# A change to a kernel

A Trainium2 kernel in Tile for eight cores. Each change is traced through the code before it is run; then its result is given, and at the end why.

## The inputs

From the reference program:

~~~python
kernel_name = 'mk_sandwich_d1_jaxref_r4_6f7050'
~~~

The reference program's inputs, by name, type and shape, before any split over the cores:

~~~text
L0_attn_x: bfloat16 [2, 2048, 256]
L0_attn_w_qkv: bfloat16 [256, 768]
L0_attn_w_proj: bfloat16 [256, 256]
L0_attn_q_gamma: bfloat16 [16]
L0_attn_q_beta: bfloat16 [16]
L0_attn_k_gamma: bfloat16 [16]
L0_attn_k_beta: bfloat16 [16]
L0_ffn_router_w: bfloat16 [8, 256]
L0_ffn_experts_bias: bfloat16 [8]
L0_ffn_w1: bfloat16 [8, 256, 512]
L0_ffn_w3: bfloat16 [8, 256, 512]
L0_ffn_w2: bfloat16 [8, 512, 256]
L0_ffn_sw1: bfloat16 [1, 256, 512]
L0_ffn_sw3: bfloat16 [1, 256, 512]
L0_ffn_sw2: bfloat16 [1, 512, 256]
~~~

## The kernel

This version passes the check below.

~~~python
import concourse.bass as bass
import concourse.tile as tile
from concourse import mybir
from concourse.masks import make_identity
from collections import defaultdict
from contextlib import ExitStack
F32 = mybir.dt.float32
BF = mybir.dt.bfloat16
HF = mybir.dt.float16
U32 = mybir.dt.uint32
I32 = mybir.dt.int32
ALU = mybir.AluOpType
ACTF = mybir.ActivationFunctionType
AX = mybir.AxisListType
ET = mybir.EngineType
EPS = 1e-5
P = 128
NB = 4
NT = 16
H = 16
D = 16
C = 256
E = 9
HID = 512
RSQRT_MAGIC = float(0x5F3759DF)
SAFE = 80.0
def input_shard_spec():
    return {"L0_attn_x": ("core_a", None, None)}
def kernel(tc, ins, outs):
    nc = tc.nc
    out = outs[0]
    x = ins["L0_attn_x"]
    V, S, G, PE, SY = nc.vector, nc.scalar, nc.gpsimd, nc.tensor, nc.sync
    with ExitStack() as ctx:
        const = ctx.enter_context(tc.sbuf_pool(name="const", bufs=1))
        work = ctx.enter_context(tc.sbuf_pool(name="work", bufs=2))
        small = ctx.enter_context(tc.sbuf_pool(name="small", bufs=4))
        ptp = ctx.enter_context(tc.sbuf_pool(name="ptp", bufs=4))
        pss = ctx.enter_context(tc.psum_pool(name="pss", bufs=2))
        psa = ctx.enter_context(tc.psum_pool(name="psa", bufs=1))
        psx = ctx.enter_context(tc.psum_pool(name="psx", bufs=3))
        pid = SY.partition_id()
        gq = const.tile([P, D], BF, name="gq")
        bq = const.tile([P, D], BF, name="bq")
        gk = const.tile([P, D], BF, name="gk")
        wqkv = const.tile([P, 2, 768], BF, name="wqkv")
        S.dma_start(out=wqkv[:], in_=ins["L0_attn_w_qkv"][:, :].rearrange("(c p) n -> p c n", p=P))
        S.dma_start(out=gq[:], in_=ins["L0_attn_q_gamma"][:].partition_broadcast(P))
        S.dma_start(out=bq[:], in_=ins["L0_attn_q_beta"][:].partition_broadcast(P))
        S.dma_start(out=gk[:], in_=ins["L0_attn_k_gamma"][:].partition_broadcast(P))
        xt = []
        for j in range(4):
            t = const.tile([P, 4, C], BF, name=f"x{j}")
            off = ((pid + j) % 4) * 512
            SY.dma_start(out=t[:], in_=x[0, bass.ds(off, 512), :].rearrange("(p n) d -> p n d", n=4))
            xt.append(t)
        ident = const.tile([P, P], BF, name="ident")
        make_identity(nc, ident[:])
        identh = const.tile([P, P], HF, name="identh")
        V.tensor_copy(identh[:], ident[:])
        KT = const.tile([P, 4, 2048], HF, name="KT")
        QT = const.tile([P, 4, 512], HF, name="QT")
        VA = const.tile([P, NT, H, D + 1], HF, name="VA")
        shift = const.tile([P, NB, H], HF, name="shift")
        kaug = [const.tile([P, H, 32], HF, name=f"kaug{i}") for i in range(4)]
        qaug = const.tile([P, H, 32], HF, name="qaug")
        nhalf = const.tile([P, 1], F32, name="nhalf")
        G.memset(nhalf[:], -0.5)
        for t in kaug + [qaug]:
            G.memset(t[:].bitcast(U32), 0)
        for t in kaug:
            G.memset(t[:, :, D], 1.0)
        G.memset(VA[:, :, :, D], 1.0)
        iota8 = const.tile([P, 8], F32, name="iota8")
        G.iota(iota8[:], [[1, 8]], base=0, channel_multiplier=0, allow_small_or_imprecise_dtypes=True)
        ebias = const.tile([P, 8], BF, name="ebias")
        rw = const.tile([8, C], BF, name="rw")
        rwT = const.tile([P, 2, 8], HF, name="rwT")
        wp = const.tile([P, 2, C], BF, name="wp")
        w1 = const.tile([P, E, 2, HID], BF, name="w1")
        w3 = const.tile([P, E, 2, HID], BF, name="w3")
        w2 = const.tile([P, E, 4, C], BF, name="w2")
        SY.dma_start(out=wp[:], in_=ins["L0_attn_w_proj"][:, :].rearrange("(c p) n -> p c n", p=P))
        SY.dma_start(out=ebias[:], in_=ins["L0_ffn_experts_bias"][:].partition_broadcast(P))
        SY.dma_start(out=rw[:], in_=ins["L0_ffn_router_w"][:, :])
        for e in [8] + list(range(8)):
            if e == 8:
                a, b, c = ins["L0_ffn_sw1"][0, :, :], ins["L0_ffn_sw3"][0, :, :], ins["L0_ffn_sw2"][0, :, :]
            else:
                a, b, c = ins["L0_ffn_w1"][e, :, :], ins["L0_ffn_w3"][e, :, :], ins["L0_ffn_w2"][e, :, :]
            SY.dma_start(out=w1[:, e], in_=a.rearrange("(c p) h -> p c h", p=P))
            SY.dma_start(out=w3[:, e], in_=b.rearrange("(c p) h -> p c h", p=P))
            SY.dma_start(out=w2[:, e], in_=c.rearrange("(k p) d -> p k d", p=P))
        wc = const.tile([P, 2, 768], HF, name="wc")
        def centre(lo):
            src = wqkv[:, :, lo:lo + 256].rearrange("p c (h d) -> p c h d", d=D)
            mw = small.tile([P, 2, H], F32, name="mw")
            V.tensor_reduce(mw[:], src, AX.X, ALU.add)
            for c in range(2):
                V.scalar_tensor_tensor(wc[:, c, lo:lo + 256].rearrange("p (h d) -> p h d", d=D),
                                       mw[:, c].unsqueeze(2).broadcast_to([P, H, D]), -1.0 / D, src[:, c],
                                       ALU.mult, ALU.add)
        qa = const.tile([P, D], F32, name="qa")
        qb = const.tile([P, D], F32, name="qb")
        flag = const.tile([P, 1], I32, name="flag")
        def q_affine():
            V.scalar_tensor_tensor(qa[:], gq[:], 0.25, gk[:], ALU.mult, ALU.mult)
            V.scalar_tensor_tensor(qb[:], bq[:], 0.25, gk[:], ALU.mult, ALU.mult)
            am = small.tile([P, 1], F32, name="am")
            V.tensor_reduce(am[:], qa[:], AX.X, ALU.max, apply_absolute_value=True)
            bm = small.tile([P, 1], F32, name="bm")
            V.tensor_reduce(bm[:], qb[:], AX.X, ALU.add, apply_absolute_value=True)
            mb = small.tile([P, 1], F32, name="mb")
            V.tensor_scalar(mb[:], am[:], 4.0, bm[:], ALU.mult, ALU.add)
            V.tensor_scalar(flag[:], mb[:], SAFE / 8.0, None, ALU.is_gt)
            V.tensor_scalar(shift[:].rearrange("p n h -> p (n h)"), mb[:].broadcast_to([P, NB * H]), -4.0, None, ALU.mult)
        def rsqrt(dst, v, shape):
            y = small.tile(shape, F32, name="ry")
            V.tensor_scalar(y[:].bitcast(I32), v.bitcast(I32), -0.5, RSQRT_MAGIC, ALU.mult, ALU.add)
            for it in range(2):
                a = small.tile(shape, F32, name="ra")
                V.scalar_tensor_tensor(a[:], y[:], -0.5, y[:], ALU.mult, ALU.mult)
                V.tensor_tensor(a[:], a[:], v, ALU.mult)
                y2 = small.tile(shape, F32, name="ry")
                V.scalar_tensor_tensor(dst if it == 1 else y2[:], a[:], 1.5, y[:], ALU.add, ALU.mult)
                y = y2
        xh = {}
        def norm(tbs):
            k = len(tbs)
            mv = small.tile([P, k, 2], F32, name=f"xmv{k}")
            for i, tb in enumerate(tbs):
                st = small.tile([P, 6], F32, name="st")
                V.bn_stats(st[:], xt[tb // 4][:, tb % 4, :])
                V.bn_aggr(mv[:, i, :], st[:])
            ve = small.tile([P, k], F32, name=f"xve{k}")
            V.tensor_scalar(ve[:], mv[:, :, 1], EPS, None, ALU.add)
            rs = small.tile([P, k], F32, name=f"xrs{k}")
            G.tensor_tensor(rs[:], ve[:], nhalf[:].broadcast_to([P, k]), ALU.pow)
            for i, tb in enumerate(tbs):
                if i % 2 == 0:
                    xh[tb // 2] = work.tile([P, 2, C], HF, name="xh", bufs=4)
                V.tensor_scalar(xh[tb // 2][:, i % 2, :], xt[tb // 4][:, tb % 4, :], mv[:, i, 0:1], rs[:, i:i + 1],
                                ALU.subtract, ALU.mult)
        xTs, kin, kss, kau = {}, {}, {}, {}
        def stA(pr):
            px = psx.tile([P, 2, 2, P], HF, name="x")
            for i in range(2):
                for c in range(2):
                    PE.transpose(px[:, c, i, :], xh[pr][:, i, c * P:(c + 1) * P], identh[:])
            xT = const.tile([P, 2, 2, P], HF, name=f"xTo{pr}") if pr < 2 else work.tile([P, 2, 2, P], HF, name="xT")
            V.tensor_copy(xT[:], px[:])
            xTs[pr] = xT
        def stB(pr, i):
            xT = xTs[pr]
            t = psx.tile([P, 512], F32, name="x")
            for c in range(2):
                PE.matmul(t[:], lhsT=xT[:, c, i, :], rhs=wc[:, c, 256:768], start=c == 0, stop=c == 1)
            if i == 0:
                kin[pr] = work.tile([P, 2, C], HF, name="kin")
                kss[pr] = small.tile([P, 2, H], F32, name="kss")
            S.copy(kin[pr][:, i, :], t[:, :C])
            S.copy(VA[:, 2 * pr + i, :, :D], t[:, C:].rearrange("p (h d) -> p h d", d=D))
            sq = work.tile([P, C], HF, name="sq")
            G.tensor_tensor(sq[:], kin[pr][:, i, :], kin[pr][:, i, :], ALU.mult)
            V.tensor_reduce(kss[pr][:, i, :], sq[:].rearrange("p (h d) -> p h d", d=D), AX.X, ALU.add)
            if i == 1:
                knorm(pr)
        def knorm(pr, eng=None):
            v = small.tile([P, 2, H], F32, name="kv")
            V.tensor_scalar(v[:], kss[pr][:], 1.0 / D, EPS, ALU.mult, ALU.add)
            rs = small.tile([P, 2, H], F32, name="krs")
            rsqrt(rs[:], v[:], [P, 2, H])
            kau[pr] = kaug[2 * (pr % 2):2 * (pr % 2) + 2]
            for i in range(2):
                (eng or G).tensor_tensor(kau[pr][i][:, :, :D], kin[pr][:, i, :].rearrange("p (h d) -> p h d", d=D),
                                         rs[:, i, :].unsqueeze(2).broadcast_to([P, H, D]), ALU.mult)
        def stC(pr):
            pt = psx.tile([P, 4, 2, P], HF, name="x")
            for i in range(2):
                for g in range(4):
                    PE.transpose(pt[:, g, i, :], kau[pr][i][:, 4 * g:4 * g + 4, :].rearrange("p h d -> p (h d)"), identh[:])
            V.tensor_copy(KT[:, :, pr * 256:(pr + 1) * 256].rearrange("p g (i t) -> p g i t", i=2), pt[:])
        def stQ(n):
            xT, i = xTs[n // 2], n % 2
            pq = psx.tile([P, 512], F32, name="x")
            for c in range(2):
                PE.matmul(pq[:, :C], lhsT=xT[:, c, i, :], rhs=wc[:, c, :256], start=c == 0, stop=c == 1)
            sq = work.tile([P, C], F32, name="sqq")
            S.activation(sq[:], pq[:, :C], ACTF.Square)
            q1 = work.tile([P, H, D], F32, name="q1")
            V.tensor_tensor(q1[:], pq[:, :C].rearrange("p (h d) -> p h d", d=D),
                            qa[:].unsqueeze(1).broadcast_to([P, H, D]), ALU.mult)
            ss = small.tile([P, H], F32, name="ssq")
            V.tensor_reduce(ss[:], sq[:].rearrange("p (h d) -> p h d", d=D), AX.X, ALU.add)
            vq = small.tile([P, H], F32, name="vq")
            V.tensor_scalar(vq[:], ss[:], 1.0 / D, EPS, ALU.mult, ALU.add)
            rq = small.tile([P, H], F32, name="rq")
            rsqrt(rq[:], vq[:], [P, H])
            V.tensor_tensor(q1[:], q1[:], rq[:].unsqueeze(2).broadcast_to([P, H, D]), ALU.mult)
            V.tensor_tensor(qaug[:, :, :D], q1[:], qb[:].unsqueeze(1).broadcast_to([P, H, D]), ALU.add)
            V.tensor_copy(qaug[:, :, D], shift[:, n, :])
        def stQT(n):
            pt = psx.tile([P, 4, P], HF, name="x")
            for g in range(4):
                PE.transpose(pt[:, g, :], qaug[:, 4 * g:4 * g + 4, :].rearrange("p h d -> p (h d)"), identh[:])
            V.tensor_copy(QT[:, :, n * P:(n + 1) * P], pt[:])
        avs, pts = {}, {}
        def qk(i):
            n, tb, p = i // 32, (i // 2) % 16, i % 2
            s = pss.tile([P, 1024], F32, name="s")
            for g in range(4):
                for b in range(2):
                    r = 2 * p + b
                    PE.matmul(s[:, b * 512 + g * P:b * 512 + (g + 1) * P],
                              lhsT=KT[32 * r:32 * r + 32, g, tb * P:(tb + 1) * P],
                              rhs=QT[32 * r:32 * r + 32, g, n * P:(n + 1) * P], start=True, stop=True)
            return s
        def av(i):
            pt = pts.pop(i)
            n, tb, p = i // 32, (i // 2) % 16, i % 2
            if i % 32 == 0:
                avs[n] = psa.tile([P, H, D + 1], F32, name="av")
            a = avs[n]
            for b in range(2):
                for g in range(4):
                    h = 4 * g + 2 * p + b
                    PE.matmul(a[:, h, :], lhsT=pt[:, b * 512 + g * P:b * 512 + (g + 1) * P],
                              rhs=VA[:, tb, h, :], start=(i % 32 == 0 and b == 0 and g == 0),
                              stop=(tb == NT - 1), skip_group_check=True)
        def ln_stats(src):
            st = small.tile([P, 6], F32, name="lst")
            V.bn_stats(st[:], src)
            mv = small.tile([P, 2], F32, name="lmv")
            V.bn_aggr(mv[:], st[:])
            ve = small.tile([P, 1], F32, name="ve")
            V.tensor_scalar(ve[:], mv[:, 1:2], EPS, None, ALU.add)
            rs = small.tile([P, 1], F32, name="lrs")
            G.tensor_tensor(rs[:], ve[:], nhalf[:], ALU.pow)
            return mv, rs
        blk = defaultdict(dict)
        def h_out(n):
            B, a = blk[n], avs[n]
            rec = small.tile([P, H], F32, name="rec")
            V.reciprocal(rec[:], a[:, :, D])
            B["o"] = work.tile([P, H, D], HF, name="o")
            V.tensor_tensor(B["o"][:], a[:, :, :D], rec[:].unsqueeze(2).broadcast_to([P, H, D]), ALU.mult)
        def h_oT(n):
            B = blk[n]
            po = psx.tile([P, 2, P], HF, name="x")
            for c in range(2):
                PE.transpose(po[:, c, :], B["o"][:, 8 * c:8 * c + 8, :].rearrange("p h d -> p (h d)"), identh[:])
            B["oT"] = work.tile([P, 2, P], HF, name="oT")
            V.tensor_copy(B["oT"][:], po[:])
        def h_proj(n):
            B = blk[n]
            pp = psx.tile([P, 512], F32, name="x")
            for c in range(2):
                PE.matmul(pp[:, :C], lhsT=B["oT"][:, c, :], rhs=wp[:, c, :], start=c == 0, stop=c == 1)
            mv, rs = ln_stats(pp[:, :C])
            t = work.tile([P, C], F32, name="t")
            V.tensor_scalar(t[:], pp[:, :C], mv[:, 0:1], rs[:], ALU.subtract, ALU.mult)
            x1 = work.tile([P, C], F32, name="x1", bufs=3)
            V.tensor_tensor(x1[:], t[:], xt[0][:, n, :], ALU.add)
            mv, rs = ln_stats(x1[:])
            xn = work.tile([P, C], HF, name="xn")
            V.tensor_scalar(xn[:], x1[:], mv[:, 0:1], rs[:], ALU.subtract, ALU.mult)
            B["x1"], B["xn"] = x1, xn
        def h_xT(n):
            B = blk[n]
            px = psx.tile([P, 2, P], HF, name="x")
            for c in range(2):
                PE.transpose(px[:, c, :], B["xn"][:, c * P:(c + 1) * P], identh[:])
            B["xT"] = work.tile([P, 2, P], HF, name="x2T")
            V.tensor_copy(B["xT"][:], px[:])
        def h_router(n):
            B = blk[n]
            pl = psx.tile([P, 512], F32, name="x")
            for i in range(2):
                PE.matmul(pl[:, :8], lhsT=B["xT"][:, i, :], rhs=rwT[:, i, :], start=i == 0, stop=i == 1)
            lg = small.tile([P, 8], F32, name="lg")
            V.tensor_tensor(lg[:], pl[:, :8], ebias[:], ALU.add)
            mx = small.tile([P, 8], F32, name="mx")
            V.max(mx[:], lg[:])
            ix = small.tile([P, 8], U32, name="ix")
            V.max_index(ix[:], mx[:], lg[:])
            dl = small.tile([P, 1], F32, name="dl")
            V.tensor_tensor(dl[:], mx[:, 0:1], mx[:, 1:2], ALU.subtract)
            ixf = small.tile([P, 2], F32, name="ixf")
            V.tensor_copy(ixf[:], ix[:, 0:2])
            B["dl"], B["ixf"] = dl, ixf
        def h_weights(n):
            B = blk[n]
            th0 = small.tile([P, 1], F32, name="th0")
            S.activation(th0[:], B["dl"][:], ACTF.Tanh, scale=0.5)
            wa = small.tile([P, 1], F32, name="wa")
            V.tensor_scalar(wa[:], th0[:], 1.0, 0.25, ALU.add, ALU.mult)
            wb = small.tile([P, 1], F32, name="wb")
            V.tensor_scalar(wb[:], wa[:], -1.0, 0.5, ALU.mult, ALU.add)
            cw1 = small.tile([P, 8], F32, name="cw1")
            V.tensor_scalar(cw1[:], iota8[:], B["ixf"][:, 0:1], wa[:], ALU.is_equal, ALU.mult)
            cw2 = small.tile([P, 8], F32, name="cw2")
            V.tensor_scalar(cw2[:], iota8[:], B["ixf"][:, 1:2], wb[:], ALU.is_equal, ALU.mult)
            B["cw"] = small.tile([P, 8], F32, name="cw")
            V.tensor_tensor(B["cw"][:], cw1[:], cw2[:], ALU.add)
        order = [8] + list(range(8))
        def m_half(n, ei, half, silu):
            B, e = blk[n], order[ei]
            gu = psx.tile([P, 2, 2, P], F32, name="x")
            for wi, w in enumerate((w1, w3)):
                for k in range(2):
                    hb = 2 * half + k
                    for c in range(2):
                        PE.matmul(gu[:, wi, k, :], lhsT=w[:, e, c, hb * P:(hb + 1) * P], rhs=B["xT"][:, c, :],
                                  start=c == 0, stop=c == 1)
            if half == 0:
                B["h", ei] = work.tile([P, 4, P], BF, name="h", bufs=3)
            h = B["h", ei][:, 2 * half:2 * half + 2, :]
            th = work.tile([P, 2, P], F32, name="th", bufs=3)
            if silu:
                S.activation(th[:], gu[:, 0], ACTF.Silu)
                V.scalar_tensor_tensor(h, th[:], 2.0, gu[:, 1], ALU.mult, ALU.mult)
            else:
                S.activation(th[:], gu[:, 0], ACTF.Tanh, scale=0.5)
                sg = work.tile([P, 2, P], F32, name="sg", bufs=3)
                V.scalar_tensor_tensor(sg[:], th[:], 1.0, gu[:, 0], ALU.add, ALU.mult)
                V.tensor_tensor(h, sg[:], gu[:, 1], ALU.mult)
        def m_down(n, ei):
            B, e = blk[n], order[ei]
            h = B.pop(("h", ei))
            py = psx.tile([P, 512], F32, name="x")
            for k in range(4):
                PE.matmul(py[:, :C], lhsT=h[:, k, :], rhs=w2[:, e, k, :], start=k == 0, stop=k == 3)
            if ei == 0:
                B["acc"] = work.tile([P, C], F32, name="acc")
                V.tensor_scalar(B["acc"][:], py[:, :C], 0.5, None, ALU.mult)
            else:
                V.scalar_tensor_tensor(B["acc"][:], py[:, :C], B["cw"][:, e:e + 1], B["acc"][:], ALU.mult, ALU.add)
        def m_final(n):
            B = blk[n]
            mv, rs = ln_stats(B["acc"][:])
            t = work.tile([P, C], F32, name="t")
            V.tensor_scalar(t[:], B["acc"][:], mv[:, 0:1], rs[:], ALU.subtract, ALU.mult)
            mine = work.tile([P, C], BF, name="mine")
            V.tensor_tensor(mine[:], t[:], B["x1"][:], ALU.add)
            every = work.tile([P, 8, C], BF, name="every", bufs=4)
            with tc.collective(replica_groups=[list(range(8))], shared_outs=[every[:]], sems=1) as cc:
                (recv,) = cc.sems
                cc.remote_dma_broadcast_einops(every[:], mine[:], remote_sem=recv, repeat="R p f -> S p R f")
                cc.wait_inc(recv, 16, acquire=[every[:]])
            SY.dma_start(out=out[:, :, :].flatten().rearrange("(r p n d) -> n p r d", r=8, p=P, n=4)[n], in_=every[:])
        def router_w():
            prw = psx.tile([P, 2, 8], BF, name="x")
            for c in range(2):
                PE.transpose(prw[:, c, :], rw[:, c * P:(c + 1) * P], ident[:8, :8])
            V.tensor_copy(rwT[:], prw[:])
        def true_max():
            G.memset(shift[:], 0.0)
            for j in range(4):
                norm([4 * j + i for i in range(4)])
                for pr in (2 * j, 2 * j + 1):
                    stA(pr)
                    stB(pr, 0)
                    stB(pr, 1)
                    stC(pr)
            for n in range(NB):
                stQ(n)
                stQT(n)
            mxs = const.tile([P, NB, H, 2], F32, name="mxs")
            for n in range(NB):
                for h in range(H):
                    g, r = h // 4, h % 4
                    for c in range(2):
                        s = pss.tile([P, 1024], F32, name="s")
                        for k in range(2):
                            lo = c * 1024 + k * 512
                            PE.matmul(s[:, k * 512:(k + 1) * 512], lhsT=QT[32 * r:32 * r + 32, g, n * P:(n + 1) * P],
                                      rhs=KT[32 * r:32 * r + 32, g, lo:lo + 512], start=True, stop=True)
                        V.tensor_reduce(mxs[:, n, h, c:c + 1], s[:], AX.X, ALU.max)
            mx1 = const.tile([P, NB, H], F32, name="mx1")
            V.tensor_reduce(mx1[:], mxs[:], AX.X, ALU.max)
            V.tensor_scalar(shift[:], mx1[:], -1.0, None, ALU.mult)
        total = NB * 32
        with tc.manual_schedule(engines={ET.PE, ET.Activation}):
            q_affine()
            centre(256)
            S.copy(wc[:, :, 512:], wqkv[:, :, 512:])
            centre(0)
            far = nc.values_load(flag[0:1, 0:1], engines=(ET.PE, ET.Activation, ET.DVE, ET.Pool), min_val=0, max_val=1)
            with tc.If(far > 0):
                true_max()
            norm([0, 1])
            stA(0)
            stB(0, 0)
            stB(0, 1)
            stQ(0)
            norm([2, 3])
            stA(1)
            stB(1, 0)
            stB(1, 1)
            norm([4, 5, 6, 7])
            stA(2)
            stQT(0)
            stC(0)
            side = defaultdict(list)
            def at(step, f, *a):
                side[step].append(lambda: f(*a))
            at(0, stB, 2, 0)
            at(1, stC, 1)
            at(1, stB, 2, 1)
            at(2, stA, 3)
            at(4, stC, 2)
            for m in range(3, 8):
                if m % 2 == 0:
                    at(max(0, 4 * m - 18), norm, [2 * m + i for i in range(4)])
                if m > 3:
                    at(4 * m - 12, stA, m)
                at(4 * m - 9, stB, m, 0)
                at(4 * m - 8, stB, m, 1)
                at(4 * m - 3, stC, m)
            at(24, router_w)
            for n, st in ((1, 22), (2, 48), (3, 80)):
                at(st, stQ, n)
                at(st + 6, stQT, n)
            end = 0
            for n in range(NB):
                b = 32 * (n + 1)
                at(b, h_out, n)
                at(b + 1, h_oT, n)
                at(b + 2, h_proj, n)
                at(b + 8, h_xT, n)
                at(b + 9, h_router, n)
                at(b + 11, h_weights, n)
                for k in range(18):
                    st = b + 10 + (k * 32 // 18 if n < NB - 1 else k)
                    at(st, m_half, n, k // 2, k % 2, st >= total)
                    if k % 2 == 1:
                        at(st + 2, m_down, n, k // 2)
                at(st + 3, m_final, n)
                end = max(end, st + 4)
            s_next = qk(0)
            ready = []
            for i in range(end):
                if i < total:
                    s_cur = s_next
                    if i + 1 < total:
                        s_next = qk(i + 1)
                    pts[i] = ptp.tile([P, 1024], BF, name="pt")
                    S.activation(pts[i][:], s_cur[:], ACTF.Exp)
                while ready and (ready[0] % 32 or i >= ready[0] + 2):
                    av(ready.pop(0))
                if i < total:
                    ready.append(i)
                    if i % 32 == 31 and i == total - 1:
                        while ready:
                            av(ready.pop(0))
                for f in side[i]:
                    f()
~~~

## The check

Each version is built for the chip and then run in the instruction-level simulator with its race detector on. The run must end, and the outputs must be finite and agree with the reference within bounds. A version can fail by a data race, a semaphore race, a deadlock, NaN or inf, wrong values, a read of memory that it has not written, or a refusal by the build. The simulator fills memory that was never written with NaN and refuses most reads of bytes that still belong to an earlier tile. Tile gives a tile its slot at its first write; tiles of one tag take their slots in the order in which the code first writes them, while other ready work may be reordered; a deadlock over slots is found when the kernel is built. The race detector takes semaphore waits and drains, with what follows from them, as order. Queue order serves between TensorE's matmuls and transposes, except in the row-tile case below; on another engine it does not order a compute instruction's write after an earlier compute instruction's read, whatever the distance. It also counts as data races, when nothing orders them, two engines on one PSUM bank and 32-partition quadrant, reads included; two matmuls from different row tiles of one tiling mode into one bank and quadrant; and two Pool instructions in which different Q7 cores both read or both write the same 16 partitions, the cores being counted from each operand's start partition. A wait on an engine's compute instruction covers its earlier compute instructions. Most reads of SBUF or PSUM bytes last written under another tensor's name are refused, padding included.

## Change 1, to the kernel above

~~~diff
--- before.py
+++ after.py
@@ -44,10 +44,10 @@
         bq = const.tile([P, D], BF, name="bq")
         gk = const.tile([P, D], BF, name="gk")
         wqkv = const.tile([P, 2, 768], BF, name="wqkv")
-        S.dma_start(out=wqkv[:], in_=ins["L0_attn_w_qkv"][:, :].rearrange("(c p) n -> p c n", p=P))
         S.dma_start(out=gq[:], in_=ins["L0_attn_q_gamma"][:].partition_broadcast(P))
         S.dma_start(out=bq[:], in_=ins["L0_attn_q_beta"][:].partition_broadcast(P))
         S.dma_start(out=gk[:], in_=ins["L0_attn_k_gamma"][:].partition_broadcast(P))
+        S.dma_start(out=wqkv[:], in_=ins["L0_attn_w_qkv"][:, :].rearrange("(c p) n -> p c n", p=P))
         xt = []
         for j in range(4):
             t = const.tile([P, 4, C], BF, name=f"x{j}")
@@ -57,7 +57,6 @@
         ident = const.tile([P, P], BF, name="ident")
         make_identity(nc, ident[:])
         identh = const.tile([P, P], HF, name="identh")
-        V.tensor_copy(identh[:], ident[:])
         KT = const.tile([P, 4, 2048], HF, name="KT")
         QT = const.tile([P, 4, 512], HF, name="QT")
         VA = const.tile([P, NT, H, D + 1], HF, name="VA")
@@ -91,11 +90,14 @@
             SY.dma_start(out=w1[:, e], in_=a.rearrange("(c p) h -> p c h", p=P))
             SY.dma_start(out=w3[:, e], in_=b.rearrange("(c p) h -> p c h", p=P))
             SY.dma_start(out=w2[:, e], in_=c.rearrange("(k p) d -> p k d", p=P))
-        wc = const.tile([P, 2, 768], HF, name="wc")
+        wcs = {k: const.tile([P, 2, 768], HF, name=k + "wc") for k in ("", "f")}
+        pf = [""]
         def centre(lo):
+            wc = wcs[pf[0]]
             src = wqkv[:, :, lo:lo + 256].rearrange("p c (h d) -> p c h d", d=D)
             mw = small.tile([P, 2, H], F32, name="mw")
             V.tensor_reduce(mw[:], src, AX.X, ALU.add)
+            yield
             for c in range(2):
                 V.scalar_tensor_tensor(wc[:, c, lo:lo + 256].rearrange("p (h d) -> p h d", d=D),
                                        mw[:, c].unsqueeze(2).broadcast_to([P, H, D]), -1.0 / D, src[:, c],
@@ -121,9 +123,8 @@
                 a = small.tile(shape, F32, name="ra")
                 V.scalar_tensor_tensor(a[:], y[:], -0.5, y[:], ALU.mult, ALU.mult)
                 V.tensor_tensor(a[:], a[:], v, ALU.mult)
-                y2 = small.tile(shape, F32, name="ry")
-                V.scalar_tensor_tensor(dst if it == 1 else y2[:], a[:], 1.5, y[:], ALU.add, ALU.mult)
-                y = y2
+                last, y = y, None if it else small.tile(shape, F32, name="ry")
+                V.scalar_tensor_tensor(dst if it else y[:], a[:], 1.5, last[:], ALU.add, ALU.mult)
         xh = {}
         def norm(tbs):
             k = len(tbs)
@@ -136,9 +137,10 @@
             V.tensor_scalar(ve[:], mv[:, :, 1], EPS, None, ALU.add)
             rs = small.tile([P, k], F32, name=f"xrs{k}")
             G.tensor_tensor(rs[:], ve[:], nhalf[:].broadcast_to([P, k]), ALU.pow)
+            yield
             for i, tb in enumerate(tbs):
                 if i % 2 == 0:
-                    xh[tb // 2] = work.tile([P, 2, C], HF, name="xh", bufs=4)
+                    xh[tb // 2] = work.tile([P, 2, C], HF, name=pf[0] + "xh", bufs=4)
                 V.tensor_scalar(xh[tb // 2][:, i % 2, :], xt[tb // 4][:, tb % 4, :], mv[:, i, 0:1], rs[:, i:i + 1],
                                 ALU.subtract, ALU.mult)
         xTs, kin, kss, kau = {}, {}, {}, {}
@@ -147,63 +149,90 @@
             for i in range(2):
                 for c in range(2):
                     PE.transpose(px[:, c, i, :], xh[pr][:, i, c * P:(c + 1) * P], identh[:])
-            xT = const.tile([P, 2, 2, P], HF, name=f"xTo{pr}") if pr < 2 else work.tile([P, 2, 2, P], HF, name="xT")
+            if pr < 2:
+                xT = const.tile([P, 2, 2, P], HF, name=f"{pf[0]}xTo{pr}")
+            else:
+                xT = work.tile([P, 2, 2, P], HF, name=pf[0] + "xT")
+            yield
             V.tensor_copy(xT[:], px[:])
             xTs[pr] = xT
-        def stB(pr, i):
-            xT = xTs[pr]
+        def kv(pr, i):
             t = psx.tile([P, 512], F32, name="x")
             for c in range(2):
-                PE.matmul(t[:], lhsT=xT[:, c, i, :], rhs=wc[:, c, 256:768], start=c == 0, stop=c == 1)
+                PE.matmul(t[:], lhsT=xTs[pr][:, c, i, :], rhs=wcs[pf[0]][:, c, 256:768], start=c == 0, stop=c == 1)
+            return t
+        def evac_kv(pr, i, t):
             if i == 0:
-                kin[pr] = work.tile([P, 2, C], HF, name="kin")
-                kss[pr] = small.tile([P, 2, H], F32, name="kss")
+                kin[pr] = work.tile([P, 2, C], HF, name=pf[0] + "kin")
             S.copy(kin[pr][:, i, :], t[:, :C])
             S.copy(VA[:, 2 * pr + i, :, :D], t[:, C:].rearrange("p (h d) -> p h d", d=D))
-            sq = work.tile([P, C], HF, name="sq")
+        def stB(pr, i):
+            t = kv(pr, i)
+            yield
+            evac_kv(pr, i, t)
+            if i == 0:
+                kss[pr] = small.tile([P, 2, H], F32, name="kss")
+            sq = work.tile([P, C], HF, name=pf[0] + "sq")
             G.tensor_tensor(sq[:], kin[pr][:, i, :], kin[pr][:, i, :], ALU.mult)
             V.tensor_reduce(kss[pr][:, i, :], sq[:].rearrange("p (h d) -> p h d", d=D), AX.X, ALU.add)
             if i == 1:
                 knorm(pr)
-        def knorm(pr, eng=None):
+        def kscale(eng, pr, i, rs):
+            kau[pr] = kaug[2 * (pr % 2):2 * (pr % 2) + 2]
+            eng.tensor_tensor(kau[pr][i][:, :, :D], kin[pr][:, i, :].rearrange("p (h d) -> p h d", d=D),
+                              rs.unsqueeze(2).broadcast_to([P, H, D]), ALU.mult)
+        def knorm(pr):
             v = small.tile([P, 2, H], F32, name="kv")
             V.tensor_scalar(v[:], kss[pr][:], 1.0 / D, EPS, ALU.mult, ALU.add)
             rs = small.tile([P, 2, H], F32, name="krs")
             rsqrt(rs[:], v[:], [P, 2, H])
-            kau[pr] = kaug[2 * (pr % 2):2 * (pr % 2) + 2]
             for i in range(2):
-                (eng or G).tensor_tensor(kau[pr][i][:, :, :D], kin[pr][:, i, :].rearrange("p (h d) -> p h d", d=D),
-                                         rs[:, i, :].unsqueeze(2).broadcast_to([P, H, D]), ALU.mult)
-        def stC(pr):
-            pt = psx.tile([P, 4, 2, P], HF, name="x")
-            for i in range(2):
+                kscale(G, pr, i, rs[:, i, :])
+        def stC(pr, blocks=(0, 1)):
+            pt = psx.tile([P, 4, len(blocks), P], HF, name="x")
+            for k, i in enumerate(blocks):
                 for g in range(4):
-                    PE.transpose(pt[:, g, i, :], kau[pr][i][:, 4 * g:4 * g + 4, :].rearrange("p h d -> p (h d)"), identh[:])
-            V.tensor_copy(KT[:, :, pr * 256:(pr + 1) * 256].rearrange("p g (i t) -> p g i t", i=2), pt[:])
-        def stQ(n):
-            xT, i = xTs[n // 2], n % 2
+                    PE.transpose(pt[:, g, k, :], kau[pr][i][:, 4 * g:4 * g + 4, :].rearrange("p h d -> p (h d)"), identh[:])
+            lo = (2 * pr + blocks[0]) * P
+            V.tensor_copy(KT[:, :, lo:lo + len(blocks) * P].rearrange("p g (i t) -> p g i t", t=P), pt[:])
+        def qmm(n):
             pq = psx.tile([P, 512], F32, name="x")
             for c in range(2):
-                PE.matmul(pq[:, :C], lhsT=xT[:, c, i, :], rhs=wc[:, c, :256], start=c == 0, stop=c == 1)
-            sq = work.tile([P, C], F32, name="sqq")
-            S.activation(sq[:], pq[:, :C], ACTF.Square)
-            q1 = work.tile([P, H, D], F32, name="q1")
+                PE.matmul(pq[:, :C], lhsT=xTs[n // 2][:, c, n % 2, :], rhs=wcs[pf[0]][:, c, :256], start=c == 0, stop=c == 1)
+            return pq
+        def qscale(n, pq, rq):
+            q1 = work.tile([P, H, D], F32, name=pf[0] + "q1")
             V.tensor_tensor(q1[:], pq[:, :C].rearrange("p (h d) -> p h d", d=D),
                             qa[:].unsqueeze(1).broadcast_to([P, H, D]), ALU.mult)
+            yield
+            V.tensor_tensor(q1[:], q1[:], rq.unsqueeze(2).broadcast_to([P, H, D]), ALU.mult)
+            V.tensor_tensor(qaug[:, :, :D], q1[:], qb[:].unsqueeze(1).broadcast_to([P, H, D]), ALU.add)
+            V.tensor_copy(qaug[:, :, D], shift[:, n, :])
+        def stQ(n):
+            pq = qmm(n)
+            yield
+            sq = work.tile([P, C], F32, name=pf[0] + "sqq")
+            S.activation(sq[:], pq[:, :C], ACTF.Square)
+            rq = small.tile([P, H], F32, name="rq")
+            sc = qscale(n, pq, rq[:])
+            next(sc)
             ss = small.tile([P, H], F32, name="ssq")
             V.tensor_reduce(ss[:], sq[:].rearrange("p (h d) -> p h d", d=D), AX.X, ALU.add)
             vq = small.tile([P, H], F32, name="vq")
             V.tensor_scalar(vq[:], ss[:], 1.0 / D, EPS, ALU.mult, ALU.add)
-            rq = small.tile([P, H], F32, name="rq")
             rsqrt(rq[:], vq[:], [P, H])
-            V.tensor_tensor(q1[:], q1[:], rq[:].unsqueeze(2).broadcast_to([P, H, D]), ALU.mult)
-            V.tensor_tensor(qaug[:, :, :D], q1[:], qb[:].unsqueeze(1).broadcast_to([P, H, D]), ALU.add)
-            V.tensor_copy(qaug[:, :, D], shift[:, n, :])
-        def stQT(n):
+            finish(sc)
+        def stQT(n, eng=None):
             pt = psx.tile([P, 4, P], HF, name="x")
             for g in range(4):
                 PE.transpose(pt[:, g, :], qaug[:, 4 * g:4 * g + 4, :].rearrange("p h d -> p (h d)"), identh[:])
-            V.tensor_copy(QT[:, :, n * P:(n + 1) * P], pt[:])
+            if eng is None:
+                V.tensor_copy(QT[:, :, n * P:(n + 1) * P], pt[:])
+            else:
+                eng.copy(QT[:, :, n * P:(n + 1) * P], pt[:])
+        def finish(gen):
+            for _ in gen or ():
+                pass
         avs, pts = {}, {}
         def qk(i):
             n, tb, p = i // 32, (i // 2) % 16, i % 2
@@ -312,6 +341,7 @@
                     for c in range(2):
                         PE.matmul(gu[:, wi, k, :], lhsT=w[:, e, c, hb * P:(hb + 1) * P], rhs=B["xT"][:, c, :],
                                   start=c == 0, stop=c == 1)
+            yield
             if half == 0:
                 B["h", ei] = work.tile([P, 4, P], BF, name="h", bufs=3)
             h = B["h", ei][:, 2 * half:2 * half + 2, :]
@@ -354,16 +384,20 @@
                 PE.transpose(prw[:, c, :], rw[:, c * P:(c + 1) * P], ident[:8, :8])
             V.tensor_copy(rwT[:], prw[:])
         def true_max():
+            pf[0] = "f"
             G.memset(shift[:], 0.0)
+            finish(centre(256))
+            finish(centre(0))
+            S.copy(wcs["f"][:, :, 512:], wqkv[:, :, 512:])
             for j in range(4):
-                norm([4 * j + i for i in range(4)])
+                finish(norm([4 * j + i for i in range(4)]))
                 for pr in (2 * j, 2 * j + 1):
-                    stA(pr)
-                    stB(pr, 0)
-                    stB(pr, 1)
+                    finish(stA(pr))
+                    finish(stB(pr, 0))
+                    finish(stB(pr, 1))
                     stC(pr)
             for n in range(NB):
-                stQ(n)
+                finish(stQ(n))
                 stQT(n)
             mxs = const.tile([P, NB, H, 2], F32, name="mxs")
             for n in range(NB):
@@ -379,46 +413,77 @@
             mx1 = const.tile([P, NB, H], F32, name="mx1")
             V.tensor_reduce(mx1[:], mxs[:], AX.X, ALU.max)
             V.tensor_scalar(shift[:], mx1[:], -1.0, None, ALU.mult)
+            pf[0] = ""
         total = NB * 32
-        with tc.manual_schedule(engines={ET.PE, ET.Activation}):
+        with tc.manual_schedule(engines={ET.PE, ET.Activation, ET.DVE}):
+            V.tensor_copy(identh[:], ident[:])
             q_affine()
-            centre(256)
-            S.copy(wc[:, :, 512:], wqkv[:, :, 512:])
-            centre(0)
             far = nc.values_load(flag[0:1, 0:1], engines=(ET.PE, ET.Activation, ET.DVE, ET.Pool), min_val=0, max_val=1)
             with tc.If(far > 0):
                 true_max()
-            norm([0, 1])
-            stA(0)
-            stB(0, 0)
-            stB(0, 1)
-            stQ(0)
-            norm([2, 3])
-            stA(1)
-            stB(1, 0)
-            stB(1, 1)
-            norm([4, 5, 6, 7])
-            stA(2)
-            stQT(0)
-            stC(0)
+            S.copy(wcs[""][:, :, 512:], wqkv[:, :, 512:])
+            n0, n1, ck, cq = norm([0, 1]), norm([2, 3]), centre(256), centre(0)
+            next(ck)
+            next(n0)
+            finish(ck)
+            finish(n0)
+            a0, a1, a2 = stA(0), stA(1), stA(2)
+            next(a0)
+            next(cq)
+            finish(a0)
+            finish(cq)
+            k0, k1, pq = kv(0, 0), kv(0, 1), qmm(0)
+            next(n1)
+            sq0 = work.tile([P, 3, C], F32, name="sq0", bufs=1)
+            ss0 = small.tile([P, 3, H], F32, name="ss0")
+            v0 = small.tile([P, 3, H], F32, name="v0")
+            rs0 = small.tile([P, 3, H], F32, name="rs0")
+            for i, t in enumerate((k0, k1, pq)):
+                S.activation(sq0[:, i, :], t[:, :C], ACTF.Square)
+            evac_kv(0, 0, k0)
+            evac_kv(0, 1, k1)
+            finish(n1)
+            for i in range(2):
+                V.tensor_reduce(ss0[:, i, :], sq0[:, i, :].rearrange("p (h d) -> p h d", d=D), AX.X, ALU.add)
+            sc = qscale(0, pq, rs0[:, 2, :])
+            next(sc)
+            V.tensor_reduce(ss0[:, 2, :], sq0[:, 2, :].rearrange("p (h d) -> p h d", d=D), AX.X, ALU.add)
+            V.tensor_scalar(v0[:], ss0[:], 1.0 / D, EPS, ALU.mult, ALU.add)
+            next(a1)
+            rsqrt(rs0[:], v0[:], [P, 3, H])
+            kscale(G, 0, 1, rs0[:, 1, :])
+            kscale(V, 0, 0, rs0[:, 0, :])
+            finish(sc)
+            finish(a1)
+            b10, b11 = stB(1, 0), stB(1, 1)
+            next(b10)
+            next(b11)
+            stC(0, (0,))
+            stQT(0, S)
+            stC(0, (1,))
+        with tc.manual_schedule(engines={ET.PE, ET.Activation}):
             side = defaultdict(list)
             def at(step, f, *a):
                 side[step].append(lambda: f(*a))
-            at(0, stB, 2, 0)
-            at(1, stC, 1)
-            at(1, stB, 2, 1)
-            at(2, stA, 3)
-            at(4, stC, 2)
+            posts = [b10, b11]
+            n4 = norm([4, 5, 6, 7])
+            finish(n4)
+            at(0, stA, 2)
+            at(2, stB, 2, 0)
+            at(2, stC, 1)
+            at(3, stB, 2, 1)
+            at(4, stA, 3)
+            at(7, stC, 2)
             for m in range(3, 8):
                 if m % 2 == 0:
                     at(max(0, 4 * m - 18), norm, [2 * m + i for i in range(4)])
                 if m > 3:
-                    at(4 * m - 12, stA, m)
+                    at(4 * m - 11, stA, m)
                 at(4 * m - 9, stB, m, 0)
                 at(4 * m - 8, stB, m, 1)
-                at(4 * m - 3, stC, m)
+                at(4 * m - 2, stC, m)
             at(24, router_w)
-            for n, st in ((1, 22), (2, 48), (3, 80)):
+            for n, st in ((1, 21), (2, 48), (3, 80)):
                 at(st, stQ, n)
                 at(st + 6, stQT, n)
             end = 0
@@ -434,9 +499,9 @@
                     st = b + 10 + (k * 32 // 18 if n < NB - 1 else k)
                     at(st, m_half, n, k // 2, k % 2, st >= total)
                     if k % 2 == 1:
-                        at(st + 2, m_down, n, k // 2)
-                at(st + 3, m_final, n)
-                end = max(end, st + 4)
+                        at(st + 3, m_down, n, k // 2)
+                at(st + 4, m_final, n)
+                end = max(end, st + 5)
             s_next = qk(0)
             ready = []
             for i in range(end):
@@ -446,12 +511,18 @@
                         s_next = qk(i + 1)
                     pts[i] = ptp.tile([P, 1024], BF, name="pt")
                     S.activation(pts[i][:], s_cur[:], ACTF.Exp)
+                for g in posts:
+                    finish(g)
+                posts = []
                 while ready and (ready[0] % 32 or i >= ready[0] + 2):
                     av(ready.pop(0))
                 if i < total:
                     ready.append(i)
-                    if i % 32 == 31 and i == total - 1:
+                    if i == total - 1:
                         while ready:
                             av(ready.pop(0))
                 for f in side[i]:
-                    f()
+                    g = f()
+                    if g is not None:
+                        next(g)
+                        posts.append(g)
~~~

### Trace

1. Hunks in order.
   - The `wqkv` load moves behind the gamma loads. The `identh` copy moves into the manual block.
   - `wc` becomes `wcs[""]` and `wcs["f"]`. `centre` becomes a generator.
   - `rsqrt` no longer makes an unused `ry` tile.
   - `norm`, `stA`, `stB`, `stQ` and `m_half` gain a `yield`. Names in `work` and `xTo` take the prefix `pf[0]`.
   - `kv`, `evac_kv`, `kscale`, `qmm`, `qscale` and `finish` are split out. `stC` takes `blocks`, and `stQT` takes an engine.
   - `true_max` sets `pf[0]="f"`, computes its own centred weights and restores `""`.
   - The prologue becomes manual on DVE too, with the new tiles `sq0`, `ss0`, `v0` and `rs0`.
   - The main loop has a new `side` schedule, and `posts` finishes each generator one step later.

2. Space.
   - `const`: weights `w1`, `w3`, `w2` 55296, KT 16384, VA 8704, xt 8192, both wc 6144, QT 4096, kaug 4096, xTo with fxTo 4096, and smaller tiles come to about 114.4 KB.
   - `work`: about 67.6 KB, including `every` 16384, xh with fxh 8192 and `sq0` 3072. `ptp` is 8192.
   - `small` is several KB. The total is near 198 KB against about 208 KiB usable, so it fits.
   - PSUM: pss 4 banks, psa 1, psx 3, which is 8.

3. `rsqrt`: `last, y = y, None if it else small.tile(...)` parses as a pair. Trip 0 writes the new `y` from `last`; trip 1 writes `dst` from `last` and never uses `y`. The arithmetic is unchanged.

4. Does the prologue run out of psx slots?
   - `k0, k1, pq` take three. `next(a1)` needs a fourth. k0 is read only on ScalarE, by Square and `evac_kv(0, 0, k0)`, both issued before, so a slot is freed.
   - `next(b10)` and `next(b11)` take the k1 and pq slots, whose readers are already emitted. Both then stay open until `posts`.
   - `stC(0, (0,))` takes the a1 slot after `finish(a1)`. `stQT(0, S)` takes the same slot after the V copy, and `stC(0, (1,))` takes it after the ScalarE copy. Slots come from a free pool, so one slot serves all three. No cycle.

5. New operands. `eng.copy(QT[...], pt[:])` reads fp16 PSUM on ScalarE; the Trainium skill allows ScalarE to read any dtype from PSUM at an element-aligned address. `kscale(G, ...)` touches only SBUF. `rs0` is wholly written by `rsqrt(rs0[:], ...)` before `kscale` and `finish(sc)` read it. Legal.

6. Prologue data. `finish(cq)` writes `wc[:, :, :256]` before `qmm(0)`; `finish(ck)` and the ScalarE copy write the rest before `kv`. Generators are lazy, and `pf[0]` is `""` by their first `next`. Right.

7. Main loop, order within a trip: at trip i, `qk(i + 1)` is emitted at the top, then Exp, then `posts` are finished, then `av`, and `side[i]` comes last. A generator from `side[i]` therefore completes at trip i+1.

8. When does `stB` see its `xT`?
   - pr 2: stA at 0, `xTs[2]` set at trip 1, stB at 2 and 3. Good.
   - pr 4: stA at 4*4-11 = 5, set at 6, stB at 7. Good. pr 7: stA at 17, set at 18, stB at 19. Good.
   - pr 3: now `at(4, stA, 3)`, so `xTs[pr] = xT` executes in `posts` of trip 5. But `at(4 * m - 9, stB, m, 0)` with m=3 gives trip 3, and `at(4 * m - 8, stB, m, 1)` gives trip 4.
   - `kv(3, 0)` runs inside `next(g)` of trip 3 and looks up `xTs[3]` two trips too early. In trip 4, stA is listed before stB(3, 1), but `next` only emits its transposes. Both halves read too early.

9. Is that a KeyError? No: `true_max()` has been traced, and its `finish(stA(3))` left the `fxT` tile in `xTs[3]`. So `lhsT=xTs[pr][:, c, i, :]` reads the branch's tile. Its only writer is `V.tensor_copy(xT[:], px[:])` inside `tc.If(far > 0)`.
   Does keeping it alive starve `fxT`, which has two slots? pr 3 holds one, and prs 4 to 7 can pass through the other in turn. No certain deadlock.

10. Is the branch taken? `flag` is `mb > SAFE / 8.0`, that is mb > 10, where mb is 4*max|0.25*gq*gk| + sum|0.25*bq*gk|. For gammas near 1 and small betas this is near 1; for unit-normal draws it is still around 5. The drawing function is not printed, but ordinary draws leave it untaken. Then the `fxT` bytes were never written and hold NaN. If taken, the tile would hold the same normalised rows and the fault would be hidden.

11. When does each `stC` land against `qk`? pr covers tb 2pr and 2pr+1; `qk(i)` uses tb = (i//2)%16.
   - pr 1: stC in `side[2]`; tb 2 is first read by `qk(4)`, emitted at the top of trip 3. Good.
   - pr 3: stC at 10; tb 6 is read by `qk(12)` at trip 11. Good. pr 7: stC at 26, `qk(28)` at trip 27. Good.
   - pr 2: `at(7, stC, 2)`. tb 4 is read by `qk(8)`, emitted at the top of trip 7, before `side[7]`. It reads KT columns 512 to 639, which `stC` (lo = 4*128 = 512) writes afterwards. PE is in manual order, so this holds on every schedule. Tile orders the later write after the read, so it is no race.
   With the branch untaken, those KT bytes are also unwritten.

12. Consequence. `kv(3, 0)` multiplies NaN into `t`. `evac_kv` puts it in `kin[3]` and `VA[:, 6]`, and it goes on to KT columns 768 onward. `qk(8)` independently yields NaN scores, and Exp gives NaN in `pts[8]`. `av` sums NaN into `avs[0]`, then `h_out`, the layer norms and the broadcast carry it to `out`. Build-time tracking has writers for both tensors (the branch), so the build has a dependency to follow and no plain unwritten tile.

13. Remaining places. `m_down` at st+3 follows the half-1 post at st+1; `h` has 3 buffers with at most about two live. `m_final` at st+4 follows the last `m_down`, and `end` is st+5. stQ(1) at 21 and stQT at 27 precede `qk(32)` at trip 31; stQT(2) at 54 precedes `qk(64)` at 63. These hold.

14. Weighing. Two certain ordering slips, `stB(3, *)` before `xTs[3]` is renewed and `stC(2)` after `qk(8)`, read bytes that until then only the skipped branch writes. The `stB(3, 0)` read comes first, at trip 3. The NaN fill then reaches the arithmetic and the outputs. A report naming the unwritten read itself is the nearest alternative. The forecast is a failure by NaN.

Verdict before the run: it produces NaN or inf (chance of passing: 5 in 100).

### Result

The version read memory that it had not written, or went out of bounds.

~~~text
concourse.bass_interp.WorkerFailure: Worker process crashed during simulation: 1 (exit code 1), 2 (exit code 1), 3 (exit code 1), 4 (exit code 1), 5 (exit code 1), 6 (exit code 1), 7 (exit code 1), 8 (exit code 1)
Worker 1 raised RuntimeError: Attempt to read data for sbuf tensor fxT_445 (id: 95) accessed memory that's uninitialized
(The other workers' errors are in this exception's `raised`, and on stderr.)
~~~

## Trying a fix

Steps 8 and 9 found it: `fxT_445` is a branch tile left in `xTs`, likely `xTs[3]`, read by `stB(3, 0)` in trip 3. A repair that leaves `stB(3, 0)` in trip 3 must finish `stA(3)` by then. Step 11's same slip, `stC(2)` after `qk(8)`, needs trip 6 at latest.

~~~diff
--- before.py
+++ after.py
@@ -473,6 +473,6 @@
             at(2, stC, 1)
             at(3, stB, 2, 1)
-            at(4, stA, 3)
-            at(7, stC, 2)
+            at(2, stA, 3)
+            at(6, stC, 2)
             for m in range(3, 8):
                 if m % 2 == 0:
~~~

`stA(3)` now starts in `side[2]` and sets `xTs[3]` in the posts of trip 3, before both halves of `stB(3, *)`. `stC(2)` in `side[6]` follows `knorm(2)` of trip 4 and precedes `qk(8)` in trip 7. Trip 2 needs three `psx` slots at most, two of them left open; no space is added. What remains is a second fault that the first hid. A pass is likely. Chance of passing: 83 in 100.

The patched version passed the check.

The pass bears out `at(2, stA, 3)` and `at(6, stC, 2)` together; neither was run alone, nor was the patched version run on a chip. The patch cures the fault: `xTs[3]` is set before its first lookup, and no wait or barrier is added. It gives up only the later places of `stA(3)` and `stC(2)`; the split stages and `posts` stay. The report names the tile and not the `xTs` entry, but a recount leaves only `xTs[3]`: of the pairs that use `fxT`, 2 and 4 to 7 have their entry set one trip before its first lookup in the loop.

## Why change 1 failed

The deciding rule is the check's: most reads of memory that the version has not written are refused, this one among them. Tracing an arm fills `xTs`, but an untaken arm writes no bytes, and a Python lookup cannot tell the two apart.

Before the change, `stA` had no `yield`, so `at(2, stA, 3)` set the entry within trip 2. The old `at(4, stC, 2)` likewise wrote its KT columns well ahead of `qk(8)`.

A chip's results would be harmed (not run): the code feeds leftover SBUF bytes into the keys and values of pair 3.

The trace in hindsight. The ordering slips were found, but the predicted symptom was wrong: the simulator refused the read before any NaN travelled. Steps 8 to 10 decided it. False are step 12, "`kv(3, 0)` multiplies NaN into `t`", and step 14, "The NaN fill then reaches the arithmetic and the outputs": the read itself was refused. Step 12's "`qk(8)` independently yields NaN scores" is false in the same way: its KT bytes were unwritten too, so that read would also be refused. Step 14's "nearest alternative" was the real outcome.

The result settles step 10's guess, resting on the unprinted `setup_float32`, that the branch is skipped, and step 9's slot doubt, since the kernel built. The second fault of step 11, `at(7, stC, 2)` after `qk(8)`, recounts correctly; the run stopped at another tensor, and the patched version moves `stC(2)` to 6.

To carry over. When a stage is split at a `yield` and finished one trip later, recount for every pair, the first loop trip included, when its dictionary entry is set and looked up. Check also whether a conditional branch traced earlier left an entry that hides a missing one.
